# A change to a kernel

A Trainium2 kernel in raw Bass. Each change is traced through the code before it is run; then its result is given, and at the end why.

## The inputs

The reference program's inputs, by name, type and shape:

~~~text
L0_attn_x: float32 [2, 1024, 128]
L0_attn_Wq: float32 [128, 128]
L0_attn_bq: float32 [128]
L0_attn_Wk: float32 [128, 128]
L0_attn_bk: float32 [128]
L0_attn_Wv: float32 [128, 128]
L0_attn_bv: float32 [128]
L0_attn_Wo: float32 [128, 128]
L0_attn_bo: float32 [128]
L0_ffn_router_w: float32 [128, 8]
L0_ffn_router_b: float32 [8]
L0_ffn_expert_up: float32 [8, 512, 128]
L0_ffn_expert_down: float32 [8, 128, 512]
L1_attn_norm_w: float32 [128]
L1_attn_x_proj_w: float32 [136, 128]
L1_attn_dt_proj_w: float32 [128, 8]
L1_attn_dt_proj_b: float32 [128]
L1_attn_A_log: float32 [128, 64]
L1_attn_D: float32 [128]
L1_attn_out_proj_w: float32 [128, 128]
L1_ffn_w_router: float32 [128, 8]
L1_ffn_b_router: float32 [8]
L1_ffn_w1: float32 [8, 128, 256]
L1_ffn_b1: float32 [8, 256]
L1_ffn_w2: float32 [8, 256, 128]
L1_ffn_b2: float32 [8, 128]
~~~

## The kernel

This version passes the check below. Parts that the changes do not touch are left out, as marked.

~~~python
from contextlib import ExitStack
import numpy as np
import concourse.bass as bass
from concourse import mybir
ACT = mybir.ActivationFunctionType
ALU = mybir.AluOpType
AX = mybir.AxisListType
F32 = mybir.dt.float32
F32R = mybir.dt.float32r
BF16 = mybir.dt.bfloat16
I32 = mybir.dt.int32
U32 = mybir.dt.uint32
P = 128
D = 128
B, S = 2, 1024
T = B * S
NT = T // P
TB = 512
NTB = T // TB
TPB = TB // P
# ... lines 21 to 24 left out
H, HD = 16, 8
HG = 4
HR = 64
HP = P // HR
# ... lines 29 to 34 left out
SCALE = HD ** -0.5
MASKED = -1e30
STATE = 64
RANK = 8
CHUNK = 64
# ... lines 40 to 42 left out
TU = 4
TC = 8
NC = NSTEP // TC
NUN = NSTEP // TU
W = NM * D
HALF = W // 2
RG = 4
KR = 12
RUNS = ((0, 3), (3, 2), (5, 1))
DG = 10
NDG = -(-D // DG)
DBK = 512 // (NM * TU)
BKU = D // DBK
NPART = 3
YP = 2
TI = 4
NI = NSTEP // TI
# ... lines 60 to 63 left out
NTL = HT + E - 1
TOP = 2
NTG = TOP * HT + E - 1
LOADS = ((0, 2), (2, 7), (7, NTL))
STORES = ((0, 5), (5, 10), (10, 13), (13, NTL))
# ... lines 69 to 72 left out
GMOVE = 16 * TOP * HT
GKEEP = (16, 16)
# ... lines 75 to 83 stand in the diff
    with ExitStack() as ctx:
        def sb(name, shape, dt=F32):
            return ctx.enter_context(nc.sbuf_tensor(name, shape, dt))
# ... lines 87 to 91 left out
        xnT = sb("xnT", [P, T])
        ident = sb("ident", [P, P])
        stats = sb("stats", [P, TPB, 6])
        mv = sb("mv", [P, TPB, 2])
        veps = sb("veps", [P, NT])
        eps = sb("eps", [P, 1])
# ... lines 98 to 104 left out
        wqkv = sb("wqkv", [P, 3 * D])
        bqkv = sb("bqkv", [P, 3 * D])
# ... lines 107 to 112 stand in the diff
        osum = sb("osum", [P, 4, HG, 1])
        xpw = sb("xpw", [P, RANK + 2 * STATE])
        xpb = sb("xpb", [P, 3 * STATE])
        dtw = sb("dtw", [RANK, D])
        dtb = sb("dtb", [P, 1])
# ... lines 118 to 120 left out
        alog = sb("alog", [P, STATE])
        apart = sb("apart", [P, NPART, STATE], BF16)
# ... lines 123 to 149 left out
        arena = sb("arena", [P, ARENA])
# ... lines 151 to 202 left out
        rot = carve(2 * T + P)
        rotv = rot[:, 0:2 * T].rearrange("p (c i d) -> p c i d", c=2, d=D)
# ... lines 205 to 209 left out
        dts0 = carve(NDG * NM * TC // 2)
        decayf = [carve(TU * W) for _ in range(2)]
        hsf = [carve(W) for _ in range(3)]
# ... lines 213 to 216 left out
        usf = [stage_b[:, n * TI * 4 * D:(n + 1) * TI * 4 * D] for n in (0, 2)]
        bsf = [stage_b[:, n * TI * 4 * P:(n + 1) * TI * 4 * P] for n in (1, 3)]
        us = [f.rearrange("p (t m d) -> p t m d", m=4, d=D) for f in usf]
        bs = [f.rearrange("p (t m n) -> p t m n", m=4, n=P) for f in bsf]
        dts1 = xn[:].rearrange("p i d -> p (i d)")[:, 0:NDG * NM * TC // 2]
# ... lines 222 to 234 stand in the diff
        first_in = sem("first_in")
        x1_in = sem("x1_in")
# ... lines 237 to 247 left out
        stored = sem("stored")
        u_out = sem("u_out")
        dt0_out = sem("dt0_out")
        b_out = sem("b_out")
# ... lines 252 to 255 left out
        chain = sem("chain")
# ... lines 257 to 267 left out
        def at_least(e, s, v):
            if not (isinstance(v, int) and v <= 0):
                e.wait_ge(s, v)
# ... lines 271 to 274 left out
        ys_in = [sem("ys_in0"), sem("ys_in1")]
# ... lines 276 to 323 left out
        def relu_tasks(st, nxt):
            t = lambda w, g: (st, w, g)
            if st is relus[0]:
                before = []
                between = [(gelus[1], "gadd", 1)] + rows_of(st, 1) + [t(w, 1) for w in ROUTED]
                between += [t("add", n) for n in range(HT)] + rows_of(nxt, 0) + [(nxt, "rms", 0)]
# ... lines 330 to 339 left out
        AT = {k: sem(f"att_{k}") for k in (
            "qkv_done", "qkv_copied", "qkv_taken", "rotated",
            "causal_ready", "pads_ready", "parts", "unit_split", "v_placed", "q_turned0", "q_turned1", "k_turned0", "k_turned1", "returned",
            "returned_copied", "s_done", "max_done", "max_part", "negmax_ready",
            "st_done", "exp_done", "cut", "pv_done", "o_copied", "o_turned", "o_summed", "o_normed", "ctxT_turned", "ctxT_ready",
# ... lines 345 to 352 stand in the diff
        s_blocks = [(h, group, w)
# ... lines 354 to 393 left out
        after = [gelus[1]]
# ... lines 395 to 429 left out
        def _(sp):
# ... lines 431 to 499 left out
            def relu_tiles(st):
# ... lines 501 to 506 left out
                def put(b, stores):
                    for i0, i1 in stores:
                        sp.wait_ge(RT["y_copied"], (st["half"] + b) * NTL + i1)
                        sp.dma_start(scratch[f"ys{b}"][i0 * P:i1 * P, :].rearrange("(i p) d -> p i d", p=P), yt[:, b, i0:i1, :]
                                     ).then_inc(ys_in[b], 16)
# ... lines 512 to 521 left out
            if "scan" in stage_of:
                sp.wait_ge(apart_step, 5)
                sp.dma_start(scratch["ap"].rearrange("a d n -> d a n"), apart[:]).then_inc(stored, 16)
                sp.wait_ge(stored, 16)
                sp.wait_ge(SC["zeroed"], 2)
                for c0, na in RUNS:
                    for dg in range(DG):
                        for b in range(B):
                            r0 = KR * dg + 2 * c0 + b
                            sp.dma_start(aw[r0:r0 + 2 * na - 1:2, dg::DG, b * STATE:(b + 1) * STATE],
                                         scratch["ap"][NPART - na:NPART, dg::DG, :]).then_inc(aw_in, 16)
                def fetch_inputs(k):
                    for r in range(RG):
                        m2, hh = r // 2, r % 2
                        for c0, na in RUNS:
                            rows = slice(32 * r + 2 * c0, 32 * r + 2 * c0 + 2 * na)
                            for to, name, a0, landed in ((usf, "u", 0, u_in), (bsf, "b", NPART - na, b_in)):
                                of = scratch[name][m2, TI * k:TI * (k + 1), a0:a0 + na, :, hh, :]
                                sp.dma_start(to[k % 2][rows].rearrange("p (t n) -> p t n", t=TI),
                                             of.rearrange("t a b n -> (a b) t n")).then_inc(landed[k % 2], 16)
                def fetch_dt(k):
                    for dg in range(DG):
                        ng = len(range(dg, D, DG))
                        for c0, na in RUNS:
                            r0 = KR * dg + 2 * c0
# ... lines 547 to 577 stand in the diff
                fetch_dt(1)
                for k in range(2, NI):
                    sp.wait_ge(SC["in_done"], 3 * TI * (k - 1))
                    fetch_inputs(k)
# ... lines 582 to 590 left out
            for b in range(B):
# ... lines 592 to 598 stand in the diff
        def task_tensor(e, st, what, g):
# ... lines 600 to 602 left out
            elif what == "turn":
# ... lines 604 to 608 left out
                if bank == 0:
                    e.wait_ge(AT["proj_added"], NTB // B)
                for j in range(TPB):
                    at = xn_flat[:, bass.ds(xn_at(st, g) + j * P, P)]
                    mm = e.transpose(ps[:, bank, j * P:(j + 1) * P], at, ident[:])
                mm.then_inc(LN["tp_done"], 1)
            elif what == "glogits":
                q, bank = st["ghalf"] + g, route_bank(st, g)
                e.wait_ge(LN["xnT_ready"], st["turn"] + NTB // B * (g + 1))
                if bank == 7:
                    at_least(e, GT["slots_ready"], q)
# ... lines 620 to 623 left out
            elif what == "gcount":
# ... lines 625 to 628 left out
                to = ps[:, route_bank(st, g), HT * E:(2 * HT + 1) * E]
# ... lines 630 to 645 left out
            elif what == "rcount":
# ... lines 647 to 649 left out
                to = ps[:, 7, HT * E:(2 * HT + 1) * E]
# ... lines 651 to 783 left out
        def unit_tensor(e, items, u, par, first):
            for what, k, n in items:
# ... lines 786 to 832 left out
                elif what == "pv":
# ... lines 834 to 843 left out
                    for h in range(HG):
                        mm = e.matmul(ps[32 * h:32 * h + 32, 6 + half, q0:512], vpad[:, vp, j, h, :],
                                      probT[:, n % 2, h, 0:w], start=(j == 0), stop=(w == P),
                                      skip_group_check=True)
# ... lines 848 to 869 left out
        def context(e, g):
            for j in range(TPB):
                mm = e.transpose(ps[:, g % 2, j * P:(j + 1) * P], ctxv[:, TPB * g + j, :], ident[:])
            mm.then_inc(AT["ctxT_turned"], 1)
        def project(e, g, bank):
            e.wait_ge(AT["ctxT_ready"], g + 1)
            for j in range(TPB):
                i = TPB * g + j
                mm = e.matmul(ps[:, bank, j * P:(j + 1) * P], xnT[:, i * P:(i + 1) * P], wo[:], start=True, stop=True)
            mm.then_inc(AT["proj_done"], 1)
        def attention_tensor(e):
# ... lines 881 to 886 left out
            for g in range(EARLY, NTB):
                e.wait_ge(AT["proj_added"], g - 1)
                if g == EARLY:
                    e.wait_ge(GT["slots_ready"], after[0]["ghalf"] + 1)
# ... lines 891 to 904 stand in the diff
            u, q = unit_of(n)
            k, th = u * TU // TC, u % (TC // TU)
# ... lines 907 to 910 left out
            for j in range(DBK):
                d = q * DBK + j
                nk = KR * min(DG, D - d // DG * DG)
                of = dts[k % 2][0:nk, d // DG, :].rearrange("p (m t) -> p m t", t=TC)
                mm = e.matmul(ps[:, 4 + n % 2, j * 64:(j + 1) * 64], aw[0:nk, d, :],
                              of[:, :, th * TU:(th + 1) * TU], start=True, stop=True)
            mm.then_inc(SC["spread_done"], 1)
        def inputs(e, t, banks):
            k = t // TI
            if t % TI == 0 and 0 in banks:
                e.wait_ge(u_in[k % 2], 16 * RG * len(RUNS) * (k // 2 + 1))
                e.wait_ge(b_in[k % 2], 16 * RG * len(RUNS) * (k // 2 + 1))
            for mm_ in range(4):
                for r in banks:
                    rows = slice(32 * r, 32 * r + KR)
# ... lines 926 to 929 left out
        def state_out(e, t):
# ... lines 931 to 935 left out
            for mh in range(4):
                for ml in range(4):
                    m = 4 * mh + ml
                    mm = e.matmul(ps[32 * ml:32 * ml + 32, 6 + u % 2, 0:D], cz[:, u % 2, ml, (4 * mh + t4) * 32:(4 * mh + t4 + 1) * 32],
                                  hsf[t % 3][:, m * D:(m + 1) * D], start=(t4 == 0 and mh == 0),
                                  stop=(t4 == 3 and mh == 3), skip_group_check=True)
            mm.then_inc(SC["y_done"], 1)
        def state_turn(e, u):
            e.wait_ge(SC["y_copied"], u + 1)
            e.transpose(ps[:, 6 + u % 2, D:2 * D], ysb, ident[:]).then_inc(SC["y_turned"], 1)
        def scan_tensor(e):
            def turn_rows(g):
                if g >= 2:
                    e.wait_ge(SC["xd_ready"], g + 1)
                e.wait_ge(SC["xr_ready"], TPB * (g + 1))
                for j in range(TPB):
                    mm = e.transpose(ps[:, g, j * P:(j + 1) * P], xr[:, TPB * g + j, :], ident[:])
                mm.then_inc(SC["xr_turned"], 1)
            def low_rank(g):
                e.wait_ge(SC["xrT_ready"], g + 1)
                e.matmul(ps[0:RANK, g, :], xpw[:, 0:RANK], ut[:, g * TB:(g + 1) * TB],
                         start=True, stop=True).then_inc(SC["lo_done"], 1)
            def steps_of(g):
                e.wait_ge(SC["loT_ready"], g + 1)
                e.matmul(ps[:, g, :], dtw[:], loT[:, g % 2, :], start=True, stop=True).then_inc(SC["dt_done"], 1)
            def rows_b(g):
# ... lines 962 to 979 stand in the diff
                mm.then_inc(SC["xn_turned"], 1)
# ... lines 981 to 987 stand in the diff
                mm.then_inc(SC["skip_done"], 1)
            def turn_u(g):
                e.wait_ge(SC["u_ready"], g + 1)
                for j in range(TPB):
                    mm = e.transpose(ps[:, g, j * P:(j + 1) * P], ut[:, (TPB * g + j) * P:(TPB * g + j + 1) * P], ident[:])
                mm.then_inc(SC["u_turned"], 1)
            turn_rows(0)
            turn_rows(1)
            low_rank(0)
            low_rank(1)
            steps_of(0)
            steps_of(1)
            rows_b(0)
            rows_b(1)
            turn_norm(0)
# ... lines 1003 to 1030 stand in the diff
            inputs(e, 0, (0, 1))
            inputs(e, 0, (2, 3))
# ... lines 1033 to 1073 left out
        def _(e):
            e.wait_ge(first_in, 16 * 3)
            run_stages(e, attention_tensor, scan_tensor, gelu_mixture_tensor, relu_mixture_tensor)
        def task_scalar(e, st, what, g):
            if what == "rms":
                e.wait_ge(SC["rms_ready"], g + 1)
                half = slice(g * HT, (g + 1) * HT)
                e.activation(std[:, half], veps[:, half], ACT.Sqrt).then_inc(SC["rms_std"], 1)
            elif what == "stats":
                e.wait_ge(LN["var_ready"], st["norm"] + g + 1)
                e.activation(std[:, 0:TPB], mv[:, 0:TPB, 1], ACT.Sqrt, bias=eps[:, 0:1]).then_inc(LN["std_ready"], 1)
            elif what == "turn":
                e.wait_ge(LN["tp_done"], st["turn"] + g + 1)
                bank = task_bank(st, what, g)
                e.copy(xnT[:, bass.ts(g, TB)], ps[:, bank, :]).then_inc(LN["xnT_ready"], 1)
            elif what == "gweights":
                q = st["ghalf"] + g
                e.wait_ge(GT["shifted"], q + 1)
                e.activation(gshift[:, g], gshift[:, g], ACT.Exp).then_inc(GT["exp_done"], 1)
            elif what == "rweights":
                q = st["half"] + g
                e.wait_ge(RT["shifted"], q + 1)
                at_least(e, RT["slots_ready"], q + 1)
                e.activation(shifted8[:, g], shifted8[:, g], ACT.Exp).then_inc(RT["exp_done"], 1)
# ... lines 1098 to 1131 left out
        def relu_mixture_scalar(e, st, nxt):
# ... lines 1133 to 1136 left out
            for first, last in runs:
# ... lines 1138 to 1140 left out
                for s in range(first, last + 3):
# ... lines 1142 to 1146 left out
                    if first + 2 <= s <= last + 1:
# ... lines 1148 to 1154 left out
                        for c in range(nf):
                            a = e.activation(hT[:, n2 % 2, c, :], ps[:, 2 + n2 % 2, c * P:(c + 1) * P], ACT.Relu,
                                             bias=b1c[:, bass.ds(ex, 1), c:c + 1].rearrange("p e c -> p (e c)"))
# ... lines 1158 to 1160 left out
        def unit_scalar(e, items, u, par, first):
            for what, k, n in items:
# ... lines 1163 to 1168 left out
                elif what == "st":
# ... lines 1170 to 1176 left out
                    e.activation(probT[:, m % 2, 2 * pair:2 * pair + 2, 0:w],
                                 ps[:, 2 + 2 * pair:4 + 2 * pair, 0:w], ACT.Exp,
                                 scale=SCALE).then_inc(AT["exp_done"], 1)
                elif what == "ctx":
                    e.wait_ge(AT["ctxT_turned"], n + 1)
                    e.copy(xnT[:, n * TB:(n + 1) * TB], ps[:, n % 2, :]).then_inc(AT["ctxT_ready"], 1)
# ... lines 1183 to 1189 left out
                elif what == "ocopy":
                    e.wait_ge(AT["pv_done"], NST * v + (4, NST)[n] + 2)
                    e.copy(oT[:, n, :], ps[:, 6 + n, :]).then_inc(AT["o_copied"], 1)
        def take_qkv(e):
            for i in range(ST_, NT):
                e.wait_ge(AT["qkv_done"], i + 1)
                e.copy(qk[:, i].rearrange("p c d -> p (c d)"), ps[:, qkv_bank(i), 0:2 * D]).then_inc(AT["qkv_taken"], 1)
                e.copy(vall[:, i, :], ps[:, qkv_bank(i), 2 * D:3 * D]).then_inc(AT["qkv_taken"], 1)
        def attention_scalar(e):
# ... lines 1199 to 1204 left out
            for g in range(EARLY, NTB):
                e.wait_ge(AT["ctxT_turned"], g + 1)
                e.copy(xnT[:, g * TB:(g + 1) * TB], ps[:, g % 2, :]).then_inc(AT["ctxT_ready"], 1)
        def decay_bank(e, n):
            u, q = unit_of(n)
            d0 = q * DBK
# ... lines 1211 to 1217 stand in the diff
                e.wait_ge(SC["pool_multiplied"], YP * (TU * (u - 1) - 1))
            e.wait_ge(SC["spread_done"], n + 1)
            to = decayf[u % 2].rearrange("p (t m d) -> p t m d", t=TU, d=D)[:, :, :, d0:d0 + DBK]
# ... lines 1221 to 1226 stand in the diff
                rows = slice(64 * b, 64 * b + 64)
                to = cz[rows, u % 2, :, 16 * b:16 * b + 15 * 33 + 1:33].rearrange("p l (h t) -> p l h t", t=TU)
                of = cT[rows].rearrange("p (h l t) -> p l h t", h=4, l=4)[:, :, :, u * TU:(u + 1) * TU]
                e.copy(to, of).then_inc(SC["c_placed"], 1)
        def state_copy(e, u):
# ... lines 1232 to 1234 left out
            e.copy(ysb, ps[:, 6 + u % 2, 0:D]).then_inc(SC["y_copied"], 1)
        def state_place(e, u):
            e.wait_ge(SC["y_turned"], u + 1)
            to = yT.rearrange("p (b h l m t) -> p b m h l t", b=B, h=2, l=4, m=2)
            of = ps[:, 6 + u % 2, D:2 * D].rearrange("p (l b m h t) -> p b m h l t", l=4, b=B, m=2, h=2)
            for b in range(B):
                for m2 in range(2):
                    ins = e.copy(to[:, b, m2, :, :, u * TU:(u + 1) * TU], of[:, b, m2])
            ins.then_inc(SC["yT_ready"], 1)
        def scan_scalar(e):
            st = stage_of["scan"]
            def rows_copy(g):
                e.wait_ge(SC["xr_turned"], g + 1)
                e.copy(ut[:, g * TB:(g + 1) * TB], ps[:, g, :]).then_inc(SC["xrT_ready"], 1)
            def low_copy(g):
                e.wait_ge(SC["lo_done"], g + 1)
# ... lines 1251 to 1345 stand in the diff
            for t in range(NSTEP):
                todo = [n for n in range(ahead, ahead + (5 if t < 4 else 4)) if n < NUN * BKU]
# ... lines 1348 to 1360 left out
        @block.scalar
# ... lines 1362 to 1367 stand in the diff
            return flat[:, bass.ds(at, ST_ * D)].rearrange("p (i d) -> p i d", d=D)[:, :, 0:HG * HD].rearrange(
                "p i (h c) -> p i h c", h=HG)
        def split_heads(e, finish, u, par, at, which):
            full = {c: heads(rot, at + c * T) for c in which}
            if 0 in which:
                e.memset(qpad[:, par, :, :, AT_MAX:AT_MAX + 3], 0.0)
            for a in range(3):
                for c in which:
                    for n in (Q_PARTS, K_PARTS)[c][a]:
                        ins = e.tensor_copy(pads[c][:, par, :, :, n:n + HD], full[c] if a == 0 else rests[c])
                finish(ins)
                if a < 2:
                    for c in which:
                        n = (Q_PARTS, K_PARTS)[c][a][0]
                        ins = e.tensor_tensor(rests[c], full[c] if a == 0 else rests[c],
                                              pads[c][:, par, :, :, n:n + HD], ALU.subtract)
                    finish(ins)
        def rotate(e, then, b):
            half = D // 2
            t1 = qzf[:, 2 * S:2 * S + ST_ * half].rearrange("p (i f) -> p i f", f=half)
# ... lines 1388 to 1397 left out
        def _(e):
            def pool_chain(ins):
                pool_steps[0] += 1
                ins.then_inc(pool_step, 1)
# ... lines 1402 to 1438 left out
            def attention_pool(e):
# ... lines 1440 to 1454 left out
                for a in range(NPART):
                    e.tensor_copy(apart[:, NPART - 1 - a, :], alog[:]).then_inc(apart_step, 1)
                    if a < NPART - 1:
                        e.wait_ge(apart_step, 2 * a + 1)
                        e.tensor_tensor(alog[:], alog[:], apart[:, NPART - 1 - a, :], ALU.subtract).then_inc(apart_step, 1)
# ... lines 1460 to 1462 left out
                        pool_unit(u, par, at)
# ... lines 1464 to 1480 stand in the diff
                        cols = slice(HALF + n * 512, HALF + (n + 1) * 512)
# ... lines 1482 to 1488 left out
                        e.tensor_tensor(hsf[t % 3][:, cols], decayf[u % 2][:, t4 * W + cols.start:t4 * W + cols.stop],
                                        hsf[(t - 1) % 3][:, cols], ALU.mult).then_inc(SC["pool_multiplied"], 1)
            def clear_pads():
                for words in padf:
                    ins = e.memset(words, 0.0)
                ins.then_inc(AT["pads_ready"], 1)
# ... lines 1495 to 1499 left out
            def bias_parts():
                b2r, bias = b2p[0:NPART].rearrange("p e d -> p (e d)"), b2w.rearrange("p i d -> p (i d)")
# ... lines 1502 to 1561 left out
        def _(e):
            def link(ins):
                chained[0] += 1
                ins.then_inc(chain, 1)
                e.wait_ge(chain, chained[0])
# ... lines 1567 to 1786 left out
            def unit_vector(items, u, par, at, first):
                for what, k, n in items:
# ... lines 1789 to 1823 left out
                    elif what == "oturn":
# ... lines 1825 to 1827 left out
                        ins = e.reciprocal(osum[:], o[:, :, :, HD:HD + 1])
# ... lines 1829 to 1848 left out
            def add_input(t, n):
                banks, cols = ((slice(0, 2), slice(0, HALF)), (2, slice(HALF, HALF + 512)), (3, slice(HALF + 512, W)))[n]
                e.wait_ge(SC["in_done"], 3 * t + n + 1)
                of = ps[:, banks, :].rearrange("p a b -> p (a b)") if n == 0 else ps[:, banks, :]
                to = hsf[t % 3][:, cols]
                if t == 0:
                    e.tensor_copy(to, of).then_inc(SC["added"], 1)
# ... lines 1856 to 1860 left out
                e.tensor_tensor(to, to, of, ALU.add).then_inc(SC["added"], 1)
            def decay_state(t):
# ... lines 1863 to 1870 left out
                e.tensor_tensor(hsf[t % 3][:, 0:HALF], decayf[u % 2][:, t4 * W:t4 * W + HALF], hsf[(t - 1) % 3][:, 0:HALF],
                                ALU.mult).then_inc(SC["multiplied"], 1)
            def scan_vector(e):
                st = stage_of["scan"]
                parts = [slice(g * TB, (g + 1) * TB) for g in range(NTB)]
# ... lines 1876 to 1896 stand in the diff
                    e.wait_ge(SC["bc_done"], BCS.index(("c", 1 if g < 2 else 3)) + 1)
                    e.wait_ge(SC["dt_ready"], g + 1)
                    e.tensor_tensor(ut[:, parts[g]], zt[:, parts[g]], ut[:, parts[g]], ALU.mult).then_inc(SC["u_ready"], 1)
                def skip_add(g):
                    e.wait_ge(SC["skip_done"], g + 1)
# ... lines 1902 to 1915 stand in the diff
                    task_vector(st, "xr", i)
# ... lines 1917 to 1947 stand in the diff
                    add_input(0, n)
# ... lines 1949 to 1955 left out
                for g in range(NTB):
                    e.wait_ge(SC["proj_done"], g + 1)
                    xs = xf[:, g * TB:(g + 1) * TB]
                    e.tensor_tensor(xs, xs, ps[:, g, :], ALU.add).then_inc(SC["proj_added"], 1)
                e.wait_ge(SC["proj_added"], NTB)
            e.wait_ge(first_in, 16 * 3)
            run_stages(e, attention_vector, scan_vector, gelu_mixture_vector, relu_mixture_vector)
def constants():
# ... lines 1964 to 1966 left out
    angle = np.arange(S, dtype=np.float32)[:, None] * freq[None, :].astype(np.float32)
# ... lines 1968 to 1977 left out
def kernel(**inputs):
# ... lines 1979 to 2010 left out
    scratch = {k: nc.dram_tensor(f"{k}_parts", v, BF16, kind="Internal").ap() for k, v in shapes.items()}
    scratch.update({f"{k}{b}": nc.dram_tensor(f"{k}{b}_rows", (NTG * P, D), F32, kind="Internal").ap()
# ... lines 2013 to 2016 left out
~~~

## The check

Each version is built for the chip and then run in the instruction-level simulator with its race detector on. The run must end, and the outputs must be finite and agree with the reference within bounds. A version can fail by a data race, a semaphore race, a deadlock, NaN or inf, wrong values, a read of memory that it has not written, or a refusal by the build. The simulator fills memory that was never written with NaN and refuses most reads of bytes that still belong to an earlier tile. The race detector takes semaphore waits and drains, with what follows from them, as order. Queue order serves between TensorE's matmuls and transposes, except in the row-tile case below; on another engine it does not order a compute instruction's write after an earlier compute instruction's read, whatever the distance. It also counts as data races, when nothing orders them, two engines on one PSUM bank and 32-partition quadrant, reads included; two matmuls from different row tiles of one tiling mode into one bank and quadrant; and two Pool instructions in which different Q7 cores both read or both write the same 16 partitions, the cores being counted from each operand's start partition. A wait on an engine's compute instruction covers its earlier compute instructions. Most reads of SBUF or PSUM bytes last written under another tensor's name are refused, padding included.

## Change 1, to the kernel above

~~~diff
--- before.py
+++ after.py
@@ -75,9 +75,11 @@
 KEEP = (26, 18, 10)
 EDGE = (5, 3)
 HANDED = 34
-DT_CASTS = ((0, 0), (0, 1), (1, 0), (1, 1), (0, 2), (0, 3), (1, 2), (1, 3), (2, 0), (2, 1), (2, 2), (2, 3))
+DT_CASTS = ((0, 0), (0, 1), (1, 0), (1, 1), (2, 0), (2, 1), (0, 2), (0, 3), (1, 2), (1, 3), (2, 2), (2, 3))
 U_CASTS = ((0, 0), (0, 1), (1, 0), (1, 1), (2, 0), (2, 1), (0, 2), (0, 3), (1, 2), (1, 3), (2, 2), (2, 3))
-RESTS = ((0, 0), (0, 1), (1, 0), (1, 1), (0, 2), (0, 3), (1, 2), (1, 3))
+B_CASTS = U_CASTS
+U_RESTS = ((0, 0), (0, 1), (1, 0), (1, 1), (0, 2), (0, 3), (1, 2), (1, 3))
+DT_RESTS = ((0, 0), (0, 1), (1, 0), (1, 1), (0, 2), (0, 3), (1, 2), (1, 3))
 BCS = (("b", 0), ("b", 1), ("c", 0), ("c", 1), ("b", 2), ("b", 3), ("c", 2), ("c", 3))
 B2_STEPS = 9
 def build(nc, t_in, scratch, out):
@@ -107,6 +109,8 @@
         wo = sb("wo", [P, D])
         bo = sb("bo", [P, D])
         identb = sb("identb", [P, P], BF16)
+        minus_b = sb("minus_b", [P, P], BF16)
+        spare = sb("spare", [P, 1])
         maxima = sb("maxima", [P, ST_, HG, 2])
         maxf = maxima[:].rearrange("p i h t -> p (i h t)")
         negmax = sb("negmax", [P, ST_, HG])
@@ -222,13 +226,11 @@
         dts = [f.bitcast(BF16).rearrange("p (g n) -> p g n", g=NDG) for f in (dts0, dts1)]
         ut = xnT[:]
         yT = xnT[:]
-        zt, xd, _, soft = [decayf[0][:, n * T:(n + 1) * T] for n in range(4)]
+        zt, soft, xd = hsf[0], decayf[1][:, 3 * T:4 * T], decayf[0][:, 3 * T:4 * T]
         xr = zt.rearrange("p (i d) -> p i d", d=D)
         loT = arena[:, top[0] - W // 2:top[0]][0:RANK].rearrange("p (k t) -> p k t", k=2)
         uparts, bparts = [decayf[1][:, n * NPART * T // 2:(n + 1) * NPART * T // 2].bitcast(BF16).rearrange(
             "p (a n) -> p a n", a=NPART) for n in range(2)]
-        urest = decayf[1][:, NPART * T:NPART * T + T]
-        bfull = hsf[0]
         dtparts = arena[:, top[0] - 2 * W:top[0] - 2 * W + NPART * T // 2].bitcast(BF16).rearrange(
             "p (k a b n) -> p k a b n", k=NC, a=NPART, b=B)
         ps = ctx.enter_context(nc.psum_tensor("ps", [P, 8, 512], F32))
@@ -345,8 +347,8 @@
             "proj_done", "proj_added")}
         SC = {k: sem(f"scan_{k}") for k in (
             "rms_ready", "rms_std", "xr_ready", "xr_turned", "xrT_ready", "xn_turned", "xd_ready",
-            "zeroed", "lo_done", "loT_ready", "dt_done", "bc_done", "bf_ready", "cT_ready", "z_added", "z_ready",
-            "exp_ready", "ln_ready", "dt_ready", "u_ready", "u_turned", "u_cast", "u_rest", "b_step", "b_split", "dt_cast", "dt_rest", "skip_done", "prep_done",
+            "zeroed", "lo_done", "loT_ready", "dt_done", "bc_done", "b_rest", "cT_ready", "z_added", "z_ready",
+            "exp_ready", "ln_ready", "dt_ready", "u_ready", "u_turned", "u_cast", "u_rest", "b_cast", "dt0_cast", "dt_cast", "dt_rest", "skip_done", "prep_done",
             "spread_done", "decay_ready", "in_done", "added", "multiplied", "pool_multiplied", "c_placed", "y_done",
             "y_copied", "y_turned", "yT_ready", "proj_done", "proj_added")}
         block = ctx.enter_context(nc.Block())
@@ -547,31 +549,35 @@
                             sp.dma_start(dts[k % 2][r0:r0 + 2 * na, 0:ng, :],
                                          scratch["dt"][dg::DG, k, 0:2 * na, :].rearrange("g r n -> r g n")
                                          ).then_inc(dt_in[k % 2], 16)
-                sp.wait_ge(SC["b_split"], NTB)
-                sp.dma_start(scratch["b"].rearrange("m t a b h n -> (m t) a (b h n)"), bparts).then_inc(b_out, 16)
-                sp.wait_ge(SC["dt_cast"], NPART * NTB)
+                sp.wait_ge(SC["b_cast"], NPART * NTB)
+                for m2 in range(2):
+                    sp.dma_start(scratch["b"][m2, 0:TI].rearrange("t a b h n -> t a (b h n)"),
+                                 bparts[m2 * CHUNK:m2 * CHUNK + TI]).then_inc(stored, 16)
+                sp.wait_ge(SC["dt0_cast"], B)
                 for c0, na in RUNS:
                     sp.dma_start(scratch["dt0"][:, 2 * c0:2 * c0 + 2 * na, :],
                                  dtparts[:, 0, 0:na].rearrange("p a b n -> p (a b) n")).then_inc(dt0_out, 16)
-                sp.wait_ge(SC["u_cast"], NPART * NTB)
-                for m2 in range(2):
-                    sp.dma_start(scratch["u"][m2, 0:TI].rearrange("t a b h n -> t a (b h n)"),
-                                 uparts[m2 * CHUNK:m2 * CHUNK + TI]).then_inc(stored, 16)
                 sp.wait_ge(dt0_out, 16 * len(RUNS))
                 full = D // DG
                 sp.dma_start(dts[0][0:DG * KR, 0:full, :],
                              scratch["dt0"][0:full * DG].rearrange("(g d) r n -> (d r) g n", d=DG)).then_inc(dt_in[0], 16)
                 sp.dma_start(dts[0][0:(D - full * DG) * KR, full, :],
                              scratch["dt0"][full * DG:D].rearrange("d r n -> (d r) n")).then_inc(dt_in[0], 16)
+                sp.wait_ge(SC["u_cast"], NPART * NTB)
+                for m2 in range(2):
+                    sp.dma_start(scratch["u"][m2, 0:TI].rearrange("t a b h n -> t a (b h n)"),
+                                 uparts[m2 * CHUNK:m2 * CHUNK + TI]).then_inc(stored, 16)
+                sp.wait_ge(stored, 16 * 5)
+                fetch_inputs(0)
+                sp.wait_ge(SC["dt_cast"], NPART * NTB)
                 sp.dma_start(scratch["dt"].rearrange("d k r n -> d (k r n)"),
                              dtparts.rearrange("p k a b n -> p (k a b n)")).then_inc(dt_out, 16)
-                sp.wait_ge(b_out, 16)
-                sp.wait_ge(stored, 16 * 3)
-                fetch_inputs(0)
-                for m2 in range(2):
-                    sp.dma_start(scratch["u"][m2, TI:CHUNK].rearrange("t a b h n -> t a (b h n)"),
-                                 uparts[m2 * CHUNK + TI:(m2 + 1) * CHUNK]).then_inc(u_out, 16)
+                for name, parts, landed in (("u", uparts, u_out), ("b", bparts, b_out)):
+                    for m2 in range(2):
+                        sp.dma_start(scratch[name][m2, TI:CHUNK].rearrange("t a b h n -> t a (b h n)"),
+                                     parts[m2 * CHUNK + TI:(m2 + 1) * CHUNK]).then_inc(landed, 16)
                 sp.wait_ge(u_out, 16 * 2)
+                sp.wait_ge(b_out, 16 * 2)
                 fetch_inputs(1)
                 sp.wait_ge(dt_out, 16)
                 sp.wait_ge(SC["xn_turned"], NTB)
@@ -592,7 +598,7 @@
                 sp.wait_ge(RT["added"], (relus[-1]["half"] + b + 1) * HT)
                 sp.dma_start(out.rearrange("(i p) d -> p i d", p=P)[:, b * HT:(b + 1) * HT, :], x[:, b * HT:(b + 1) * HT, :]
                              ).then_inc(stored, 16)
-            sp.wait_ge(stored, 16 * (3 + B))
+            sp.wait_ge(stored, 16 * (5 + B))
         xn_flat = xn[:].rearrange("p i d -> p (i d)")
         def xn_at(st, g):
             return g * TB if st["kind"] in ("scan", 0, 1) else 0
@@ -891,14 +897,21 @@
                 context(e, g)
             for g in range(EARLY, NTB):
                 project(e, g, 2 + g)
+        def c_bank(g):
+            return 2 + g if g < 2 else 6 + g % 2
         def xd_bank(g):
             return 6 + g if g < 2 else g
         def dt_piece(a, g, m2):
             of = (soft if a else zt)[:, g * TB:(g + 1) * TB].rearrange("p (l m k t) -> p m k l t", l=4, m=2, t=TC)
-            return of[:, m2]
+            return of[:, m2, 1:]
         def dt_part(a, g, m2):
             j0 = m2 * 8 + g % 2 * 4
-            return dtparts[:, :, a, g // 2, j0 * TC:(j0 + 4) * TC].rearrange("p k (l t) -> p k l t", t=TC)
+            return dtparts[:, 1:, a, g // 2, j0 * TC:(j0 + 4) * TC].rearrange("p k (l t) -> p k l t", t=TC)
+        def dt0_piece(a, b):
+            of = (soft if a else zt)[:, b * S:(b + 1) * S].rearrange("p (j m k t) -> p m k j t", j=8, m=2, t=TC)
+            return of[:, :, 0]
+        def dt0_part(a, b):
+            return dtparts[:, 0, a, b, :].rearrange("p (m j t) -> p m j t", m=2, t=TC)
         def unit_of(bank):
             return bank // BKU, bank % BKU
         def spread_bank(e, n):
@@ -962,18 +975,29 @@
                 if g == 0:
                     e.wait_ge(RT["y_copied"], (relus[0]["half"] + B) * NTL)
                 if g >= 2:
-                    e.wait_ge(SC["cT_ready"], g - 1)
+                    e.wait_ge(SC["b_cast"], NPART * 2)
                 for i in range(TPB * g, TPB * (g + 1)):
                     half = STATE * (1 - i // 8)
                     mm = e.matmul(ps[:, 4 + g % 2, i % TPB * P:(i % TPB + 1) * P], ut[:, i * P:(i + 1) * P],
                                   xpb[:, half:half + P], start=True, stop=True)
                 mm.then_inc(SC["bc_done"], 1)
             def rows_c(g):
-                e.wait_ge(SC["bf_ready"], g + 1)
+                if g >= 2:
+                    e.wait_ge(SC["prep_done"], g - 1)
                 b = g // 2
-                e.matmul(ps[64 * b:64 * b + 64, 4 + g % 2, :], xpw[:, RANK + STATE:RANK + 2 * STATE],
+                e.matmul(ps[64 * b:64 * b + 64, c_bank(g), :], xpw[:, RANK + STATE:RANK + 2 * STATE],
                          ut[:, g * TB:(g + 1) * TB], start=True, stop=True).then_inc(SC["bc_done"], 1)
+            def b_rest(a, g):
+                e.wait_ge(SC["b_cast"], B_CASTS.index((a, g)) + 1)
+                e.matmul(ps[:, 4 + g % 2, :], minus_b[:], bparts[:, NPART - 1 - a, g * TB:(g + 1) * TB],
+                         start=False, stop=True, skip_group_check=True).then_inc(SC["b_rest"], 1)
+            def u_rest(a, g):
+                e.wait_ge(SC["u_cast"], U_CASTS.index((a, g)) + 1)
+                e.matmul(ps[:, g, :], minus_b[:], uparts[:, a, g * TB:(g + 1) * TB],
+                         start=False, stop=True, skip_group_check=True).then_inc(SC["u_rest"], 1)
             def turn_norm(g):
+                if g >= 2:
+                    e.wait_ge(SC["cT_ready"], g - 1)
                 e.wait_ge(LN["xn_ready"], stage_of["scan"]["norm"] + g + 1)
                 for j in range(TPB):
                     mm = e.transpose(ps[:, xd_bank(g), j * P:(j + 1) * P], xn[:, TPB * g + j, :], ident[:])
@@ -981,7 +1005,7 @@
             def skip(g):
                 e.wait_ge(SC["xd_ready"], g + 1)
                 if g >= 2:
-                    e.wait_ge(SC["prep_done"], g - 1)
+                    e.wait_ge(SC["cT_ready"], g + 1)
                 for i in range(TPB * g, TPB * (g + 1)):
                     mm = e.matmul(ps[:, 6 + g % 2, i % TPB * P:(i % TPB + 1) * P], xd[:, i * P:(i + 1) * P], opw[:],
                                   start=True, stop=True)
@@ -1003,28 +1027,43 @@
             turn_norm(1)
             rows_c(0)
             rows_c(1)
+            b_rest(0, 0)
+            b_rest(0, 1)
             skip(0)
             skip(1)
+            b_rest(1, 0)
+            b_rest(1, 1)
+            turn_u(0)
+            turn_u(1)
+            u_rest(0, 0)
+            u_rest(0, 1)
             turn_norm(2)
+            u_rest(1, 0)
+            u_rest(1, 1)
             turn_norm(3)
             turn_rows(2)
             turn_rows(3)
             low_rank(2)
             low_rank(3)
+            steps_of(2)
+            steps_of(3)
             rows_b(2)
-            steps_of(2)
             rows_b(3)
-            steps_of(3)
-            turn_u(0)
-            turn_u(1)
             rows_c(2)
             rows_c(3)
-            skip(2)
-            skip(3)
+            b_rest(0, 2)
+            b_rest(0, 3)
+            b_rest(1, 2)
+            b_rest(1, 3)
             turn_u(2)
             turn_u(3)
+            u_rest(0, 2)
+            u_rest(0, 3)
+            skip(2)
+            u_rest(1, 2)
+            u_rest(1, 3)
+            skip(3)
             e.wait_ge(aw_in, 16 * DG * len(RUNS) * B)
-            e.wait_ge(SC["cT_ready"], NTB)
             for n in range(BKU):
                 spread_bank(e, n)
             e.wait_ge(SC["prep_done"], NTB)
@@ -1211,7 +1250,7 @@
             if q == 0 and u == 0:
                 e.wait_ge(SC["skip_done"], NTB)
             if q == 0 and u == 1:
-                e.wait_ge(b_out, 16)
+                e.wait_ge(b_out, 16 * 2)
                 e.wait_ge(u_out, 16 * 2)
             if q == 0 and u >= 2:
                 e.wait_ge(SC["multiplied"], TU * (u - 1) - 1)
@@ -1221,6 +1260,8 @@
             e.activation(to, ps[:, 4 + n % 2, :].rearrange("p (d m t) -> p t m d", d=DBK, t=TU), ACT.Exp,
                          scale=-1.0).then_inc(SC["decay_ready"], 1)
         def place_c(e, u):
+            if u == 0:
+                e.wait_ge(SC["cT_ready"], NTB)
             if u >= 2:
                 e.wait_ge(SC["y_done"], TU * (u - 1))
             for b in range(B):
@@ -1251,95 +1292,106 @@
                 if g >= 2:
                     e.wait_ge(SC["dt_done"], g - 1)
                 e.copy(loT[:, g % 2, :], ps[0:RANK, g, :]).then_inc(SC["loT_ready"], 1)
+            def soft_size(g):
+                e.wait_ge(SC["z_added"], g + 1)
+                e.activation(soft[:, g * TB:(g + 1) * TB], ps[:, g, :], ACT.Abs, bias=dtb[:, 0:1]).then_inc(SC["z_ready"], 1)
             def soft_exp(g):
                 sl = soft[:, g * TB:(g + 1) * TB]
                 e.wait_ge(SC["z_ready"], g + 1)
                 e.activation(sl, sl, ACT.Exp, scale=-1.0).then_inc(SC["exp_ready"], 1)
+            def log_set():
+                e.activation(spare[:], eps[:], ACT.Ln)
             def log_plus(g):
                 sl = soft[:, g * TB:(g + 1) * TB]
                 e.wait_ge(SC["exp_ready"], g + 1)
                 e.activation(sl, sl, ACT.Ln, bias=1.0).then_inc(SC["ln_ready"], 1)
-            def b_copy(g):
+            def b_cast(a, g):
                 e.wait_ge(SC["bc_done"], BCS.index(("b", g)) + 1)
-                e.copy(bfull[:, g * TB:(g + 1) * TB], ps[:, 4 + g % 2, :]).then_inc(SC["bf_ready"], 1)
+                at_least(e, SC["b_rest"], U_RESTS.index((a - 1, g)) + 1 if a else 0)
+                e.copy(bparts[:, NPART - 1 - a, g * TB:(g + 1) * TB], ps[:, 4 + g % 2, :]).then_inc(SC["b_cast"], 1)
             def c_copy(g):
                 e.wait_ge(SC["bc_done"], BCS.index(("c", g)) + 1)
                 rows, h = slice(64 * (g // 2), 64 * (g // 2) + 64), g % 2
                 to = cT[rows].rearrange("p (m h l t) -> p h m l t", m=2, h=2, l=4)
-                e.copy(to[:, h], ps[rows, 4 + h, :].rearrange("p (l m t) -> p m l t", l=4, m=2)).then_inc(SC["cT_ready"], 1)
+                e.copy(to[:, h], ps[rows, c_bank(g), :].rearrange("p (l m t) -> p m l t", l=4, m=2)).then_inc(SC["cT_ready"], 1)
             def skip_copy(g):
                 e.wait_ge(SC["xn_turned"], g + 1)
-                if g == 0:
-                    e.wait_ge(ys_in[1], 16 * len(STORES))
                 e.activation(xd[:, g * TB:(g + 1) * TB], ps[:, xd_bank(g), :], ACT.Copy,
                              scale=dskip[:, 0:1]).then_inc(SC["xd_ready"], 1)
             def dt_cast(a, g):
-                e.wait_ge(SC["dt_rest" if a else "dt_ready"], RESTS.index((a - 1, g)) + 1 if a else g + 1)
+                e.wait_ge(SC["dt_rest" if a else "dt_ready"], DT_RESTS.index((a - 1, g)) + 1 if a else g + 1)
                 e.copy(dt_part(a, g, 0), dt_piece(a, g, 0))
                 e.copy(dt_part(a, g, 1), dt_piece(a, g, 1)).then_inc(SC["dt_cast"], 1)
             def u_cast(a, g):
-                e.wait_ge(SC["u_rest" if a else "u_turned"], RESTS.index((a - 1, g)) + 1 if a else g + 1)
-                of = ps[:, g, :] if a == 0 else urest[:, g * TB:(g + 1) * TB]
-                e.copy(uparts[:, a, g * TB:(g + 1) * TB], of).then_inc(SC["u_cast"], 1)
+                e.wait_ge(SC["u_turned"], g + 1)
+                at_least(e, SC["u_rest"], U_RESTS.index((a - 1, g)) + 1 if a else 0)
+                e.copy(uparts[:, a, g * TB:(g + 1) * TB], ps[:, g, :]).then_inc(SC["u_cast"], 1)
+            log_set()
             rows_copy(0)
             rows_copy(1)
             low_copy(0)
             low_copy(1)
-            b_copy(0)
-            b_copy(1)
+            soft_size(0)
+            soft_size(1)
             soft_exp(0)
             soft_exp(1)
             log_plus(0)
             log_plus(1)
+            b_cast(0, 0)
+            b_cast(0, 1)
             skip_copy(0)
             skip_copy(1)
             c_copy(0)
             c_copy(1)
+            b_cast(1, 0)
+            b_cast(1, 1)
+            u_cast(0, 0)
+            u_cast(0, 1)
+            b_cast(2, 0)
+            b_cast(2, 1)
             task_scalar(e, st, "stats", 2)
+            u_cast(1, 0)
+            u_cast(1, 1)
             task_scalar(e, st, "stats", 3)
-            task_scalar(e, st, "rms", 1)
             dt_cast(0, 0)
             dt_cast(0, 1)
+            task_scalar(e, st, "rms", 1)
+            log_set()
+            u_cast(2, 0)
+            u_cast(2, 1)
             skip_copy(2)
             skip_copy(3)
             rows_copy(2)
             rows_copy(3)
             low_copy(2)
             low_copy(3)
-            b_copy(2)
-            b_copy(3)
             dt_cast(1, 0)
             dt_cast(1, 1)
+            soft_size(2)
+            soft_size(3)
             soft_exp(2)
             soft_exp(3)
             log_plus(2)
             log_plus(3)
-            u_cast(0, 0)
-            u_cast(0, 1)
-            dt_cast(0, 2)
-            dt_cast(0, 3)
             c_copy(2)
             c_copy(3)
-            dt_cast(1, 2)
-            dt_cast(1, 3)
-            u_cast(1, 0)
-            u_cast(1, 1)
             dt_cast(2, 0)
             dt_cast(2, 1)
-            dt_cast(2, 2)
-            dt_cast(2, 3)
-            u_cast(2, 0)
-            u_cast(2, 1)
-            u_cast(0, 2)
-            u_cast(0, 3)
-            u_cast(1, 2)
-            u_cast(1, 3)
-            u_cast(2, 2)
-            u_cast(2, 3)
-            e.wait_ge(SC["cT_ready"], NTB)
             e.wait_ge(SC["zeroed"], 1)
             place_c(e, 0)
             place_c(e, 1)
+            dt_cast(0, 2)
+            dt_cast(0, 3)
+            u_cast(0, 2)
+            u_cast(0, 3)
+            dt_cast(1, 2)
+            u_cast(1, 2)
+            u_cast(1, 3)
+            dt_cast(1, 3)
+            u_cast(2, 2)
+            u_cast(2, 3)
+            dt_cast(2, 2)
+            dt_cast(2, 3)
             ahead = BKU
             for n in range(BKU):
                 decay_bank(e, n)
@@ -1362,6 +1414,7 @@
         def _(e):
             e.wait_ge(first_in, 16 * 3)
             e.wait_ge(pool_step, 1)
+            e.activation(minus_b[:], ident[:], ACT.Copy, scale=-1.0)
             e.copy(identb[:], ident[:]).then_inc(identb_ready, 1)
             run_stages(e, attention_scalar, scan_scalar, gelu_mixture_scalar, relu_mixture_scalar)
         def heads(flat, at):
@@ -1464,17 +1517,6 @@
                 pool_go.engine = e
                 units(pool_go)
             def scan_pool(e):
-                for g in range(NTB):
-                    part = slice(g * TB, (g + 1) * TB)
-                    e.wait_ge(SC["bf_ready"], g + 1)
-                    for a in range(NPART):
-                        e.tensor_copy(bparts[:, NPART - 1 - a, part], bfull[:, part]
-                                      ).then_inc(SC["b_split" if a == NPART - 1 else "b_step"], 1)
-                        if a < NPART - 1:
-                            e.wait_ge(SC["b_step"], 4 * g + 2 * a + 1)
-                            e.tensor_tensor(bfull[:, part], bfull[:, part], bparts[:, NPART - 1 - a, part],
-                                            ALU.subtract).then_inc(SC["b_step"], 1)
-                            e.wait_ge(SC["b_step"], 4 * g + 2 * a + 2)
                 for t in range(1, NSTEP):
                     u, t4 = t // TU, t % TU
                     for n in range(YP):
@@ -1876,21 +1918,25 @@
                 def z_add(g):
                     e.wait_ge(SC["dt_done"], g + 1)
                     e.tensor_scalar(zt[:, parts[g]], ps[:, g, :], dtb[:, 0:1], None, ALU.add).then_inc(SC["z_added"], 1)
-                def z_size(g):
-                    e.wait_ge(SC["z_added"], g + 1)
-                    e.scalar_tensor_tensor(out=soft[:, parts[g]], in0=zt[:, parts[g]], scalar=-1.0, in1=zt[:, parts[g]],
-                                           op0=ALU.mult, op1=ALU.max).then_inc(SC["z_ready"], 1)
+                def dt_first(b):
+                    for a in range(NPART):
+                        ins = e.tensor_copy(dt0_part(a, b), dt0_piece(a, b))
+                        if a < NPART - 1:
+                            link(ins)
+                            link(e.tensor_tensor(dt0_piece(1, b), dt0_piece(a, b), dt0_part(a, b), ALU.subtract))
+                    ins.then_inc(SC["dt0_cast"], 1)
+                def b_cast(a, g):
+                    e.wait_ge(SC["bc_done"], BCS.index(("b", g)) + 1)
+                    at_least(e, SC["b_rest"], U_RESTS.index((a - 1, g)) + 1 if a else 0)
+                    e.tensor_copy(bparts[:, NPART - 1 - a, parts[g]], ps[:, 4 + g % 2, :]).then_inc(SC["b_cast"], 1)
                 def dt_rest(n, g):
                     e.wait_ge(SC["dt_cast"], DT_CASTS.index((n, g)) + 1)
                     for m2 in range(2):
                         ins = e.tensor_tensor(dt_piece(1, g, m2), dt_piece(n, g, m2), dt_part(n, g, m2), ALU.subtract)
                     ins.then_inc(SC["dt_rest"], 1)
-                def u_rest(n, g):
-                    e.wait_ge(SC["u_cast"], U_CASTS.index((n, g)) + 1)
-                    of = ps[:, g, :] if n == 0 else urest[:, parts[g]]
-                    e.tensor_tensor(urest[:, parts[g]], of, uparts[:, n, parts[g]], ALU.subtract).then_inc(SC["u_rest"], 1)
                 def dt_sum(g):
                     e.wait_ge(SC["ln_ready"], g + 1)
+                    e.wait_ge(SC["z_added"], g + 1)
                     e.scalar_tensor_tensor(out=zt[:, parts[g]], in0=zt[:, parts[g]], scalar=0.0, in1=soft[:, parts[g]],
                                            op0=ALU.max, op1=ALU.add).then_inc(SC["dt_ready"], 1)
                 def u_product(g):
@@ -1902,14 +1948,15 @@
                     e.tensor_tensor(xf[:, parts[g]], xf[:, parts[g]], ps[:, 6 + g % 2, :], ALU.add).then_inc(SC["prep_done"], 1)
                 z_add(0)
                 z_add(1)
-                z_size(0)
-                z_size(1)
+                dt_sum(0)
+                dt_sum(1)
+                u_product(0)
+                u_product(1)
+                dt_first(0)
                 add_half(relus[0])
                 task_vector(st, "stats", 2)
-                dt_sum(0)
                 task_vector(st, "norm", 2)
                 task_vector(st, "stats", 3)
-                dt_sum(1)
                 task_vector(st, "norm", 3)
                 task_vector(st, "rms", 1)
                 for i in range(HT, NT):
@@ -1917,31 +1964,26 @@
                 skip_add(0)
                 skip_add(1)
                 dt_rest(0, 0)
-                u_product(0)
                 dt_rest(0, 1)
-                u_product(1)
                 z_add(2)
                 z_add(3)
-                z_size(2)
-                z_size(3)
                 dt_rest(1, 0)
                 dt_rest(1, 1)
+                b_cast(0, 2)
+                b_cast(0, 3)
+                b_cast(1, 2)
+                b_cast(1, 3)
                 dt_sum(2)
                 dt_sum(3)
-                u_rest(0, 0)
-                u_rest(0, 1)
+                dt_first(1)
+                u_product(2)
+                u_product(3)
+                b_cast(2, 2)
+                b_cast(2, 3)
                 dt_rest(0, 2)
-                u_product(2)
                 dt_rest(0, 3)
-                u_product(3)
-                u_rest(1, 0)
-                u_rest(1, 1)
                 dt_rest(1, 2)
                 dt_rest(1, 3)
-                u_rest(0, 2)
-                u_rest(0, 3)
-                u_rest(1, 2)
-                u_rest(1, 3)
                 skip_add(2)
                 skip_add(3)
                 for n in range(3):
~~~

### Trace

1. Inventory, in diff order.
- Constants: DT_CASTS reordered; B_CASTS, U_RESTS and DT_RESTS replace RESTS.
- New SBUF: minus_b [128,128] BF16, spare [128,1].
- zt moves to hsf[0], soft to decayf[1][3T:4T], xd to decayf[0][3T:4T]; urest and bfull go.
- Semaphores: b_rest, b_cast, dt0_cast in; bf_ready, b_step, b_split out.
- sync: the b store is split into first TI rows and the rest, as the u stores already were, and the u stores move; `stored` waits 5 and 5+B.
- Helpers: c_bank, dt pieces without k=0, dt0 pieces.
- TensorE: rows_b and rows_c waits, new b_rest and u_rest into PSUM banks 4/5 and 0..3, a new order.
- ScalarE: soft_size, log_set, b_cast, u_cast reading PSUM for each part, a new order, place_c wait, minus_b write.
- Pool: the bparts block goes.
- VectorE: z_size and u_rest go; dt_first and b_cast come.

2. New operands. `e.activation(minus_b[:], ident[:], ACT.Copy, scale=-1.0)` follows `e.wait_ge(pool_step, 1)`, as does the existing read of ident by the identb copy. Does b_rest read minus_b before its write is complete? Its first use waits b_cast >= 1, an increment of a later ScalarE compute instruction, and a wait on an engine's compute instruction covers its earlier compute instructions. Both matmul operands are BF16 in SBUF, and the output is fp32, 512 columns, one bank. Legal.

3. Moved buffers. T=2048. uparts takes decayf[1] words 0..3071, bparts 3072..6143, soft 6144..8191. They are disjoint. When hsf[0] takes the first state, add_input(0,n) on VectorE waits in_done, and VectorE has already waited dt_cast for (1,3), whose increments follow the ScalarE reads of zt for part 0. The u=1 decay overwrites decayf[1] after b_out >= 32 and u_out >= 32; sync issues those stores after dt_cast >= 12, so the readers of soft are done. The yt aliasing behind the dropped ys_in wait is left out, so that one cannot be judged.

4. Counts on b_cast. ScalarE makes six increments in the order (0,0),(0,1),(1,0),(1,1),(2,0),(2,1). VectorE makes (0,2),(0,3),(1,2),(1,3),(2,2),(2,3). Can they mix? rows_b(2) waits b_cast >= 6, and VectorE's (0,2) waits bc_done 5, which comes from rows_b(2). The order matches B_CASTS and reaches 12. dt_cast issues (0,0),(0,1),(1,0),(1,1),(2,0),(2,1),(0,2),(0,3),(1,2),(1,3),(2,2),(2,3), equal to the new tuple. No mixture on these counters.

5. Bank sharing. z_add(g) on VectorE and soft_size(g) on ScalarE both read bank g; soft_size waits z_added >= g+1. turn_u(0) rewrites bank 0 after u_ready 1, which follows dt_sum, which waits ln_ready, later on ScalarE than soft_size. c_bank gives 2,3,6,7; turn_norm(2) into bank 2 waits cT_ready 1, rows_c(2) into bank 6 waits prep_done 1, and skip(2) waits cT_ready 3. Ordered.

6. Progress. TensorE's b_rest(0,0) needs ScalarE b_cast(0,0), which needs only bc_done 1. ScalarE b_cast(1,0) needs b_rest 1. u_rest(0,0) needs u_cast(0,0), which is behind b_cast(1,1), which needs b_rest 2, issued before skip(0). In the second half, VectorE b_cast(1,2) needs b_rest(0,2), which TensorE issues behind rows_c(3), whose prep_done 2 comes from skip_add(1), earlier on VectorE. No cycle appears in the printed lines.

7. dt arithmetic. `|z|` now comes from ACT.Abs with bias dtb, equal to the former max(z,-z). dt_first(0) changes only k=0 words of soft, and the later pieces take `1:`. The links order its in-place steps. dt_sum(0), dt_sum(1) precede dt_first(0). Values hold.

8. Accumulation for b. rows_b(0) runs four matmuls, i=0..3, on `ps[:, 4 + g % 2, i % TPB * P:(i % TPB + 1) * P]`, each with `start=True, stop=True`. Then b_rest(0,0) writes `ps[:, 4 + g % 2, :]` with `start=False`. Which written bits are set at that point? The Trainium skill's PSUM page says that a first matmul clears the bits over the whole 2 KiB bank on the quadrants it writes, not only over its own columns, and that a non-first matmul adds where the bit is set and overwrites where it is clear.
- i=0: bits on columns 0..127.
- i=1: all cleared, bits on 128..255.
- i=2: bits on 256..383.
- i=3: bits on 384..511 only.
So b_rest(0,0) adds only on columns 384..511. Columns 0..383 are overwritten with -bf16(b), not b-bf16(b). No memset or rebuilding of bits stands between; ScalarE's b_cast(0,0) only reads the bank and could not change bits.

9. Following one value, b=1.003 in column 0 of bank 4. Part 0 is bf16(b), 1.0. After b_rest(0,0) PSUM holds -1.0. b_cast(1,0) stores -1.0. b_rest(0,0) has set the bit, so b_rest(1,0) adds +1.0 and leaves 0. Part 2 is 0. The three parts sum to 0 instead of 1.003. Column 384 ends right: 0.003 and its residue. The same happens for g=1, 2 and 3, since each rows_b(g) has four starting matmuls: three quarters of the time blocks.

10. Accumulation for u. turn_u(g) makes four fp32 transposes into columns of bank g, then u_rest uses `start=False` over all 512. The transpose's flag is not printed, so this rests on it; if it starts, the result is the same loss. If it does not start, the starting steps_of(g) matmul had set all 512 bits earlier, so transposes would behave by their own rule. Step 9 does not depend on this.

11. Reach of the fault. bparts goes to scratch["b"], then by fetch_inputs to the input matmuls that build u times B for the state. With B near 0 on three quarters of the steps the state input, y and the output change by far more than rounding. Only part products with all B parts present cancel; RUNS (0,3),(3,2),(5,1) keep most of them, so what remains is finite and wrong either way. Written zeros or negated values give no NaN.

12. Weighing. Order, counts and progress close where printed. The dropped ys_in wait is open on unseen aliasing, a possible race only. The overwritten partial sums in banks 4 and 5 occur on every schedule, give finite numbers and raise no error. Expected outcome: the run ends and the comparison with the reference fails.

Verdict before the run: it gives wrong values (chance of passing: 7 in 100).

### Result

The version failed with a data race.

~~~text
RaceCondition: Single-core race (core 0)
READ(arena) without proper synchronization with prior op WRITE(arena) which is DVE instruction #1474, but this READ is only synchronized with DVE instructions through #1471.
Prior Instruction I-25136 : DVE TensorScalarPtr wait:S[scan_z_added]>=3 out=[dt.float32@arena_set+30528:[[41984, 128], [1, 512]]] in=[dt.float32@arena_set+30528:[[41984, 128], [1, 512]], 0, dt.float32@arena_set+28480:[[41984, 128], [1, 512]]] op0=AluOpType.max reverse0=False op1=AluOpType.add reverse1=False apply_transpose=False is_tensor_scalar_addr=False is_scalar_tensor_tensor=True is_tensor_tensor_scan=False negate_second_output=False  update:S[scan_dt_ready]++1
Current Instruction I-25140 : DVE TensorCopy out=[dt.bfloat16@arena_set+63232:[[83968, 128], [1, 128]]] in=[dt.float32@arena_set+30528:[[41984, 128], [64, 2], [128, 8], [1, 8]]]  update:S[chain]++1
~~~

## Trying a fix

VectorE writes 512 floats of the arena at 30528 in the prior instruction, whose `scan_z_added>=3` marks it as `dt_sum(2)`. The current TensorCopy reads the strided k=0 words from 30528: it is the first copy of `dt_first(1)`, two calls later. `dt_first(0)` follows `u_product(1)`, which waits `dt_ready` 2, but `dt_first(1)` was placed before `u_product(2)`, with no wait, so instruction order alone precedes its read. The repair has to wait for both `dt_sum` calls of batch b; inside `dt_first` this serves both calls. Separately, steps 8 and 10 name a value fault hidden here: repeated starts clear written bits before `b_rest` and `u_rest` accumulate. One start per bank, with `turn_u` as matmuls carrying explicit flags, keeps all 512 columns set.

~~~diff
--- before.py
+++ after.py
@@ -980,5 +980,5 @@
                     half = STATE * (1 - i // 8)
                     mm = e.matmul(ps[:, 4 + g % 2, i % TPB * P:(i % TPB + 1) * P], ut[:, i * P:(i + 1) * P],
-                                  xpb[:, half:half + P], start=True, stop=True)
+                                  xpb[:, half:half + P], start=(i % TPB == 0), stop=True, skip_group_check=True)
                 mm.then_inc(SC["bc_done"], 1)
             def rows_c(g):
@@ -1014,5 +1014,6 @@
                 e.wait_ge(SC["u_ready"], g + 1)
                 for j in range(TPB):
-                    mm = e.transpose(ps[:, g, j * P:(j + 1) * P], ut[:, (TPB * g + j) * P:(TPB * g + j + 1) * P], ident[:])
+                    mm = e.matmul(ps[:, g, j * P:(j + 1) * P], ut[:, (TPB * g + j) * P:(TPB * g + j + 1) * P], ident[:],
+                                  start=(j == 0), stop=True, skip_group_check=True)
                 mm.then_inc(SC["u_turned"], 1)
             turn_rows(0)
@@ -1920,4 +1921,5 @@
                     e.tensor_scalar(zt[:, parts[g]], ps[:, g, :], dtb[:, 0:1], None, ALU.add).then_inc(SC["z_added"], 1)
                 def dt_first(b):
+                    e.wait_ge(SC["dt_ready"], NTB // B * (b + 1))
                     for a in range(NPART):
                         ins = e.tensor_copy(dt0_part(a, b), dt0_piece(a, b))
~~~

Counts 2 and 4 on `dt_ready` cover the writes of `zt` and the reads of `soft`; both come from calls earlier on VectorE, so no cycle arises. The first matmul in each bank clears its bits, the next three overwrite clear columns, and the rest matmuls then add everywhere. The product with `ident` has the orientation of the transpose. The main risk is another race in left-out aliasing, such as the buffers behind the dropped `ys_in` wait. Chance of passing: 66 in 100.

The patched version passed the check.

The run confirms the patched version as a whole, though not on a chip. The wait on `dt_ready` orders both writes before the copies, so it cures the reported race; at 2, for `dt_first(0)`, it repeats a count `u_product(1)` already waited. The written-bit edits follow the PSUM rule, but no run tested them alone, and no run showed that fault. They give up the transposes in `turn_u`.

## Why change 1 failed

The deciding rule is the check's: waits and drains, with what follows from them, count as order, and between compute instructions queue order serves only TensorE's matmuls and transposes, except in the row-tile case. Before the change ScalarE's `dt_cast` made these copies, behind `dt_ready`.

The Trainium skill (VectorE page) says the pipeline flush does not make a same-engine read-after-write safe, but one intervening DVE op removed the staleness measured. `dt_sum(3)` intervenes for `dt_sum(2)`; nothing does for `dt_sum(3)`. Whether a chip reads stale data is unclear.

The trace in hindsight. Step 7 stopped short. What it says of `dt_first(0)` holds, since `u_product(1)` waits `dt_ready` 2 before that call. It never ran b=1, so its "Values hold." was not shown for `dt_first(1)`. The call order, beside a body that waits only in `link` after its first copy, showed the gap. Step 12's claim that order closes falls with it, and so does its expected outcome, a run that ends and fails the comparison.

Steps 8 and 9 recount correctly: bits survive on 384 to 511 only. That fault is a second one, not the one reported. The patched version does not have it: `start=(i % TPB == 0)` in `rows_b`, and `start=(j == 0)` in `turn_u`, the place step 10 left conditional.

Step 11 is wrong about RUNS. With B parts 1, -1, 0, the products of u parts 0 and 1 both cancel, and only u part 2 times the leading B part remains, so most of the product is lost rather than kept.

To carry over. When a change moves a read onto the engine that writes the data, or adds a helper called once per half, check for each call that a wait or a drain, or what follows from one, orders the last write of the bytes it reads before the read; another call's neighbours may supply a wait that this call lacks.
